# A change to a kernel

A Trainium2 kernel in Tile. Each change is traced through the code before it is run; then its result is given, and at the end why.

## The inputs

From the reference program:

~~~python
kernel_name = 'mk_conv_seq_d2_conv_nchw64_00641c'
def setup_inputs(seed: int = 0):
    np.random.seed(seed)
    _w = jnp.asarray
    def _rec_inputs():
        import jax
        import jax.numpy as jnp
        _gk = jax.random.key(seed)
        x = -0.0005207 + 1.001 * jax.random.normal(jax.random.fold_in(_gk, 1), (8, 64, 64, 64), jnp.float32)
        return x
    x = _rec_inputs()
    def _L0_conv_setup():
        import jax, jax.numpy as jnp
        import numpy as np
        B, C, H, W = (8, 64, 64, 64)
        C8 = C // 8
        key = jax.random.key(seed)
        ks = jax.random.split(key, 4)
        x = jax.random.normal(ks[0], (B, C, H, W), dtype=jnp.float32)
        Wf = jax.random.normal(ks[1], (C8, C), dtype=jnp.float32) * (1.0 / np.sqrt(C))
        Wg = jax.random.normal(ks[2], (C8, C), dtype=jnp.float32) * (1.0 / np.sqrt(C))
        Wh = jax.random.normal(ks[3], (C, C), dtype=jnp.float32) * (1.0 / np.sqrt(C))
        bf = jnp.zeros((C8,), dtype=jnp.float32)
        bg = jnp.zeros((C8,), dtype=jnp.float32)
        bh = jnp.zeros((C,), dtype=jnp.float32)
        return {'x': x, 'Wf': Wf, 'bf': bf, 'Wg': Wg, 'bg': bg, 'Wh': Wh, 'bh': bh}
    _L0_conv_all = _L0_conv_setup()
    _L0_conv_in = {k: v for k, v in _L0_conv_all.items() if k in ('Wf', 'bf', 'Wg', 'bg', 'Wh', 'bh', )}
    del _L0_conv_all
    def _L1_conv_setup():
        import jax, jax.numpy as jnp
        import numpy as np
        GROUPS = 8
        EPS = 1e-05
        def group_norm(x, gamma, beta):
            b, c, h, w = x.shape
            xg = x.reshape(b, GROUPS, c // GROUPS, h, w)
            mu = jnp.mean(xg, axis=(2, 3, 4), keepdims=True)
            var = jnp.mean((xg - mu) ** 2, axis=(2, 3, 4), keepdims=True)
            xn = ((xg - mu) * jax.lax.rsqrt(var + EPS)).reshape(b, c, h, w)
            return xn * gamma[None, :, None, None] + beta[None, :, None, None]
        key = jax.random.key(seed)
        ks = jax.random.split(key, 4)
        b, c, h, w = (4, 64, 64, 64)
        x = jax.random.normal(ks[0], (b, c, h, w), dtype=jnp.float32)
        gamma = jnp.ones((c,), dtype=jnp.float32)
        beta = jnp.zeros((c,), dtype=jnp.float32)
        w_qkv = jax.random.normal(ks[1], (3 * c, c), dtype=jnp.float32) * (1.0 / np.sqrt(c))
        b_qkv = jnp.zeros((3 * c,), dtype=jnp.float32)
        w_proj = jax.random.normal(ks[2], (c, c), dtype=jnp.float32) * (1.0 / np.sqrt(c))
        b_proj = jnp.zeros((c,), dtype=jnp.float32)
        return {'x': x, 'gamma': gamma, 'beta': beta, 'w_qkv': w_qkv, 'b_qkv': b_qkv, 'w_proj': w_proj, 'b_proj': b_proj}
    _L1_conv_all = _L1_conv_setup()
    _L1_conv_in = {k: v for k, v in _L1_conv_all.items() if k in ('gamma', 'beta', 'w_qkv', 'b_qkv', 'w_proj', 'b_proj', )}
    del _L1_conv_all
    return {
        "x": x,
        "L0_conv_Wf": _L0_conv_in["Wf"],
        "L0_conv_bf": _L0_conv_in["bf"],
        "L0_conv_Wg": _L0_conv_in["Wg"],
        "L0_conv_bg": _L0_conv_in["bg"],
        "L0_conv_Wh": _L0_conv_in["Wh"],
        "L0_conv_bh": _L0_conv_in["bh"],
        "L1_conv_gamma": _L1_conv_in["gamma"],
        "L1_conv_beta": _L1_conv_in["beta"],
        "L1_conv_w_qkv": _L1_conv_in["w_qkv"],
        "L1_conv_b_qkv": _L1_conv_in["b_qkv"],
        "L1_conv_w_proj": _L1_conv_in["w_proj"],
        "L1_conv_b_proj": _L1_conv_in["b_proj"],
    }
~~~

## The kernel

This version passes the check below.

~~~python
from contextlib import ExitStack
import concourse.bass as bass
import concourse.tile as tile
from concourse import mybir
from concourse.bass import ds, ts
from concourse.masks import make_identity
from concourse._compat import with_exitstack
F32 = mybir.dt.float32
I32 = mybir.dt.int32
AF = mybir.ActivationFunctionType
ALU = mybir.AluOpType
AX = mybir.AxisListType
PSUM = bass.MemoryType.PSUM
GROUPS = 8
EPS = 1e-5
CW = 512
P = 128
SUM_MIN = 1e-10
SUM_MAX = 1e18
def column(src):
    return src.rearrange("(c o) -> c o", o=1)
@with_exitstack
def kernel_body(
    ctx: ExitStack,
    tc: tile.TileContext,
    x: bass.AP,
    WfT: bass.AP,
    bf: bass.AP,
    WgT: bass.AP,
    bg: bass.AP,
    WhT: bass.AP,
    bh: bass.AP,
    gamma: bass.AP,
    beta: bass.AP,
    WqkvT: bass.AP,
    bqkv: bass.AP,
    WpT: bass.AP,
    bp: bass.AP,
    out: bass.AP,
):
    nc = tc.nc
    args = (x, WfT, bf, WgT, bg, WhT, bh, gamma, beta, WqkvT, bqkv, WpT, bp, out)
    flag = ctx.enter_context(tc.tile_pool(name="flag", bufs=1))
    n_bad = flag.tile([1, 1], I32, name="n_bad")
    fast_path(tc, n_bad, *args)
    reg = nc.values_load(n_bad[0:1, 0:1], min_val=0, max_val=P)
    with tc.If(reg > 0):
        general_path(tc, *args)
@with_exitstack
def fast_path(
    ctx, tc, n_bad, x, WfT, bf, WgT, bg, WhT, bh, gamma, beta, WqkvT, bqkv, WpT, bp, out
):
    nc = tc.nc
    B, C, N = x.shape
    C8 = WfT.shape[1]
    NH = N // 2
    NC = NH // CW
    NT = NH // P
    TPC = CW // P
    GS = C // GROUPS
    const = ctx.enter_context(tc.tile_pool(name="const", bufs=1))
    xpool = ctx.enter_context(tc.tile_pool(name="xpool", bufs=4))
    proj = ctx.enter_context(tc.tile_pool(name="proj", bufs=2))
    ppool = ctx.enter_context(tc.tile_pool(name="ppool", bufs=8))
    work = ctx.enter_context(tc.tile_pool(name="work", bufs=2))
    small = ctx.enter_context(tc.tile_pool(name="small", bufs=2))
    ps_s = ctx.enter_context(tc.tile_pool(name="ps_s", bufs=3, space=PSUM))
    ps_a = ctx.enter_context(tc.tile_pool(name="ps_a", bufs=2, space=PSUM))
    x_tiles = {}
    def load_x(b):
        t = xpool.tile([P, NH], F32, tag="x", name=f"x_{b}")
        for k in range(2):
            for h in range(2):
                nc.sync.dma_start(
                    t[ts(h, C), ts(k, NH // 2)], x[b, :, ds(h * NH + k * (NH // 2), NH // 2)]
                )
        x_tiles[b] = t
    def both(name, src):
        t = const.tile([P, 1], F32, name=name)
        for h in range(2):
            nc.gpsimd.dma_start(t[ts(h, C), :], column(src))
        return t
    def zeros(name):
        t = const.tile([P, P], F32, name=name)
        nc.vector.memset(t, 0.0)
        return t
    def diagonal(name, src):
        t = zeros(name)
        for h in range(2):
            nc.gpsimd.dma_start(t[ts(h, C), ts(h, C)], src)
        return t
    load_x(0)
    wf, wg = zeros("wf"), zeros("wg")
    fb = const.tile([P, 1], F32, name="fb")
    gb = const.tile([P, 1], F32, name="gb")
    nc.vector.memset(fb, 0.0)
    nc.vector.memset(gb, 0.0)
    for h in range(2):
        for p in range(2):
            r = 2 * h + p
            nc.sync.dma_start(wf[ts(h, C), ds(32 * r, C8)], WfT)
            nc.sync.dma_start(wg[ts(p, C), ds(32 * r, C8)], WgT)
            nc.scalar.dma_start(fb[ds(32 * r, C8), :], column(bf))
            nc.scalar.dma_start(gb[ds(32 * r, C8), :], column(bg))
    wh = diagonal("wh", WhT)
    hb = both("hb", bh)
    load_x(1)
    ident = const.tile([P, P], F32, name="ident")
    make_identity(nc, ident)
    ones = const.tile([P, C], F32, name="ones")
    nc.vector.memset(ones, 1.0)
    gavg = const.tile([P, 2, GROUPS, GS], F32, name="gavg")
    nc.gpsimd.memset(gavg, 0.5 / GS)
    for h in range(2):
        for half in range(2):
            rows = gavg[ts(half, C), h, :, :]
            nc.gpsimd.affine_select(
                out=rows, in_=rows, compare_op=ALU.is_ge, fill=0.0,
                base=0, pattern=[[-GS, GROUPS], [0, GS]], channel_multiplier=1,
            )
            nc.gpsimd.affine_select(
                out=rows, in_=rows, compare_op=ALU.is_ge, fill=0.0,
                base=GS - 1, pattern=[[GS, GROUPS], [0, GS]], channel_multiplier=-1,
            )
    gavg = gavg.rearrange("p h g s -> p (h g s)")
    stash = const.tile([P, CW], F32, name="stash")
    def layer1_constants():
        wq = diagonal("wq", WqkvT[:, 0:C])
        wk = const.tile([P, 2, C], F32, name="wk")
        for p in range(2):
            for h in range(2):
                nc.gpsimd.dma_start(wk[ts(p, C), h, :], WqkvT[:, C : 2 * C])
        wp = diagonal("wp", WpT)
        wv = const.tile([C, C], F32, name="wv")
        nc.gpsimd.dma_start(wv, WqkvT[:, 2 * C : 3 * C])
        qb = both("qb", bqkv[0:C])
        kb = both("kb", bqkv[C : 2 * C])
        vb = both("vb", bqkv[2 * C : 3 * C])
        pb = both("pb", bp)
        gam = both("gam", gamma)
        bet = both("bet", beta)
        t0 = ps_s.tile([P, 2, CW], F32, tag="s", name="c_ps0")
        nc.tensor.transpose(t0[:C, 0, 0:C], wv, ident[0:C, 0:C])
        wvt = const.tile([C, 2, C], F32, name="wvt")
        for h in range(2):
            nc.vector.tensor_copy(wvt[:, h, :], t0[:C, 0, 0:C])
        t1 = ps_s.tile([P, 2, CW], F32, tag="s", name="c_ps1")
        nc.tensor.matmul(
            t1[:, 0, 0:C], wvt.rearrange("m h c -> m (h c)"), wp[0:C, 0:C], start=True, stop=True
        )
        wvp = zeros("wvp")
        for h in range(2):
            nc.vector.tensor_copy(wvp[ts(h, C), ts(h, C)], t1[ts(h, C), 0, 0:C])
        t2 = ps_s.tile([P, 2, CW], F32, tag="s", name="c_ps2")
        nc.tensor.matmul(t2[:, 0, 0:1], wvp, bet, start=True, stop=False)
        nc.tensor.matmul(t2[:, 0, 0:1], wp, vb, start=False, stop=True)
        nc.tensor.matmul(t2[:, 1, 0:1], wq, bet, start=True, stop=True)
        pbe = const.tile([P, 1], F32, name="pbe")
        nc.vector.tensor_add(pbe, t2[:, 0, 0:1], pb)
        qbe = const.tile([P, 1], F32, name="qbe")
        nc.vector.tensor_add(qbe, t2[:, 1, 0:1], qb)
        t3 = ps_s.tile([P, 2, CW], F32, tag="s", name="c_ps3")
        nc.tensor.matmul(
            t3[:, 0, 0:1], wk[0:C, :, :].rearrange("m h c -> m (h c)"), bet[0:C, :],
            start=True, stop=True,
        )
        kbe = const.tile([P, 1], F32, name="kbe")
        nc.vector.tensor_add(kbe, t3[:, 0, 0:1], kb)
        return wq, wk, gam, wvp, pbe, qbe, kbe
    def values(vt, src, w, c, name):
        ps = ps_s.tile([P, 2, CW], F32, tag="s", name=name)
        for t in range(TPC):
            nc.tensor.matmul(ps[:, 0, ts(t, P)], src[:, ts(t, P)], w, start=True, stop=True)
        nc.vector.tensor_copy(
            vt[:, :, ts(c, TPC), :],
            ps[:, 0, :].rearrange("k (t p c) -> k p t c", p=2, c=C),
        )
    class Attention:
        def __init__(self, index, b):
            self.index, self.b, self.name = index, b, f"l{self.kind}_{b}"
        def softmax_sums(self, esum, c):
            n = f"{self.name}_{c}"
            z = ps_s.tile([P, 2, CW], F32, tag="s", name=f"z_{n}")
            for h in range(2):
                nc.tensor.matmul(z[ts(h, C), 0, :], ones, esum[:, h, :], start=True, stop=True)
            zs = work.tile([P, CW], F32, tag="zs", name=f"zs_{n}")
            nc.scalar.copy(zs, z[:, 0, :])
            r = work.tile([P, CW], F32, tag="r", name=f"r_{n}")
            nc.vector.reciprocal(r, zs)
            for h in range(2):
                row = (self.index * NC + c) * 2 + h
                nc.sync.dma_start(stash[row : row + 1, :], r[h * C : h * C + 1, :])
            return r
        def finish(self, acc, esum, c):
            n = f"{self.name}_{c}"
            r = self.softmax_sums(esum, c)
            o = work.tile([P, CW], F32, tag="o", name=f"o_{n}")
            nc.vector.tensor_mul(o, acc, r)
            self.residual(o, c)
    class Layer0(Attention):
        kind = 0
        scale = 1.0
        def before(self):
            self.f = proj.tile([P, NH], F32, tag="f", name=f"f_{self.name}")
            self.g = proj.tile([P, NH], F32, tag="g", name=f"g_{self.name}")
            self.vt = proj.tile([P, 2, NT, C], F32, tag="vt", name=f"vt_{self.name}")
            yield from (lambda c=c: self.project(c) for c in range(NC))
        def project(self, c):
            xc = x_tiles[self.b][:, ts(c, CW)]
            ps = ps_s.tile([P, 2, CW], F32, tag="s", name=f"fg_{self.name}_{c}")
            nc.tensor.matmul(ps[:, 0, :], wf, xc, start=True, stop=True)
            nc.tensor.matmul(ps[:, 1, :], wg, xc, start=True, stop=True)
            nc.scalar.activation(self.f[:, ts(c, CW)], ps[:, 0, :], AF.Identity, bias=fb)
            nc.scalar.activation(self.g[:, ts(c, CW)], ps[:, 1, :], AF.Identity, bias=gb)
            values(self.vt, xc, wh, c, f"h_{self.name}_{c}")
        def scores(self, ps_ap, t, p, h, c):
            rows = ds(32 * (2 * h + p), C8)
            nc.tensor.matmul(
                ps_ap, self.g[rows, ts(t, P)], self.f[rows, ts(c, CW)], start=True, stop=True
            )
        def residual(self, o, c):
            xc = x_tiles[self.b][:, ts(c, CW)]
            nc.vector.scalar_tensor_tensor(xc, o, hb, xc, op0=ALU.add, op1=ALU.add)
    class Layer1(Attention):
        kind = 1
        scale = C**-0.5
        def before(self):
            self.q = proj.tile([P, NH], F32, tag="q", name=f"q_{self.name}")
            self.k = proj.tile([P, 2, NH], F32, tag="k", name=f"k_{self.name}")
            self.vt = proj.tile([P, 2, NT, C], F32, tag="vt", name=f"vt_{self.name}")
            yield self.statistics
            yield from (lambda c=c: self.project(c) for c in range(NC))
        def statistics(self):
            n = self.name
            xt = x_tiles[self.b]
            st = small.tile([P, NC, nc.vector.BN_STATS_DIM], F32, tag="st", name=f"st_{n}")
            for c in range(NC):
                nc.vector.bn_stats(st[:, c, :], xt[:, ts(c, CW)])
            mv = small.tile([P, nc.vector.BN_AGGR_DIM], F32, tag="mv", name=f"mv_{n}")
            nc.vector.bn_aggr(mv, st)
            ps = ps_s.tile([P, 2, CW], F32, tag="s", name=f"gn_{n}")
            nc.tensor.matmul(ps[:, 0, 0:1], gavg, mv[:, 0:1], start=True, stop=True)
            self.mu = small.tile([P, 1], F32, tag="mu", name=f"mu_{n}")
            nc.vector.tensor_copy(self.mu, ps[:, 0, 0:1])
            d = small.tile([P, 1], F32, tag="d", name=f"d_{n}")
            nc.vector.tensor_sub(d, mv[:, 0:1], self.mu)
            v = small.tile([P, 1], F32, tag="v", name=f"v_{n}")
            nc.vector.scalar_tensor_tensor(v, d, d, mv[:, 1:2], op0=ALU.mult, op1=ALU.add)
            nc.tensor.matmul(ps[:, 1, 0:1], gavg, v, start=True, stop=True)
            sd = small.tile([P, 1], F32, tag="sd", name=f"sd_{n}")
            nc.vector.tensor_scalar_add(sd, ps[:, 1, 0:1], EPS)
            nc.scalar.activation(sd, sd, AF.Sqrt)
            rs = small.tile([P, 1], F32, tag="rs", name=f"rs_{n}")
            nc.vector.reciprocal(rs, sd)
            self.a = small.tile([P, 1], F32, tag="a", name=f"a_{n}")
            nc.vector.tensor_mul(self.a, rs, gam)
        def project(self, c):
            n = f"{self.name}_{c}"
            xn = work.tile([P, CW], F32, tag="xn", name=f"xn_{n}")
            nc.vector.tensor_scalar(
                xn, x_tiles[self.b][:, ts(c, CW)], self.mu, self.a,
                op0=ALU.subtract, op1=ALU.mult,
            )
            ps = ps_s.tile([P, 2, CW], F32, tag="s", name=f"k_{n}")
            for p in range(2):
                nc.tensor.matmul(
                    ps[:, p, :], wk[ts(p, C), :, :].rearrange("m h c -> m (h c)"),
                    xn[ts(p, C), :], start=True, stop=True,
                )
            nc.scalar.activation(self.k[:, :, ts(c, CW)], ps, AF.Identity, bias=kbe)
            ps = ps_s.tile([P, 2, CW], F32, tag="s", name=f"q_{n}")
            nc.tensor.matmul(ps[:, 0, :], wq, xn, start=True, stop=True)
            nc.scalar.activation(self.q[:, ts(c, CW)], ps[:, 0, :], AF.Identity, bias=qbe)
            values(self.vt, xn, wvp, c, f"v_{n}")
        def scores(self, ps_ap, t, p, h, c):
            nc.tensor.matmul(
                ps_ap, self.k[ts(h, C), p, ts(t, P)], self.q[ts(h, C), ts(c, CW)],
                start=True, stop=True,
            )
        def residual(self, o, c):
            y = work.tile([P, CW], F32, tag="y", name=f"y_{self.name}_{c}")
            nc.vector.scalar_tensor_tensor(
                y, o, pbe, x_tiles[self.b][:, ts(c, CW)], op0=ALU.add, op1=ALU.add
            )
            for h in range(2):
                nc.sync.dma_start(out[self.b, :, ds(h * NH + c * CW, CW)], y[ts(h, C), :])
    def attend(at, units):
        nsteps = NC * NT
        spread = nsteps - NT // 2
        done = 0
        late = None
        ready = None
        acc = esum = None
        def weigh(c, t, es):
            nonlocal acc, esum, late
            if t == 0:
                acc = ps_a.tile([P, CW], F32, tag="a", name=f"acc_{at.name}_{c}")
                esum = work.tile([P, 2, CW], F32, tag="esum", name=f"esum_{at.name}_{c}")
            for p in range(2):
                for h in range(2):
                    nc.tensor.matmul(
                        acc[ts(h, C), :], at.vt[:, p, t, :], es[p][:, h, :],
                        start=(t == 0 and p == 0), stop=(t == NT - 1 and p == 1),
                    )
            if t == 0:
                nc.vector.tensor_add(esum, es[0], es[1])
            else:
                for p in range(2):
                    nc.vector.tensor_add(esum, esum, es[p])
            if t == NT - 1:
                late = lambda a=acc, e=esum: at.finish(a, e, c)
        for s in range(nsteps):
            c, t = divmod(s, NT)
            pss = []
            for p in range(2):
                ps = ps_s.tile([P, 2, CW], F32, tag="s", name=f"s_{at.name}_{s}_{p}")
                for h in range(2):
                    at.scores(ps[:, h, :], t, p, h, c)
                pss.append(ps)
            es = []
            for p in range(2):
                e = ppool.tile([P, 2, CW], F32, tag="e", name=f"e_{at.name}_{s}_{p}")
                nc.scalar.activation(e, pss[p], AF.Exp, scale=at.scale)
                es.append(e)
            if ready is not None:
                weigh(*ready)
            ready = (c, t, es)
            while done < len(units) and done * spread < len(units) * (s + 1):
                units[done]()
                done += 1
            if late is not None and t == 2:
                late()
                late = None
        weigh(*ready)
        late()
        for u in units[done:]:
            u()
    order = [(0, 0)]
    for b in range(1, B):
        order += [(0, b), (1, b - 1)]
    order.append((1, B - 1))
    seq = [(Layer0 if l == 0 else Layer1)(i, b) for i, (l, b) in enumerate(order)]
    for u in seq[0].before():
        u()
    wq, wk, gam, wvp, pbe, qbe, kbe = layer1_constants()
    for i, at in enumerate(seq):
        if i + 2 < len(seq) and seq[i + 2].kind == 0 and seq[i + 2].b not in x_tiles:
            load_x(seq[i + 2].b)
        nxt = list(seq[i + 1].before()) if i + 1 < len(seq) else []
        attend(at, nxt)
    ok = work.tile([P, CW], F32, tag="ok", name="ok")
    nc.vector.tensor_scalar(ok, stash, 1.0 / SUM_MAX, None, op0=ALU.is_ge)
    nc.vector.scalar_tensor_tensor(ok, stash, 1.0 / SUM_MIN, ok, op0=ALU.is_le, op1=ALU.mult)
    least = small.tile([P, 1], F32, tag="least", name="least")
    nc.vector.tensor_reduce(least, ok, axis=AX.X, op=ALU.min)
    bad = small.tile([P, 1], F32, tag="bad", name="bad")
    nc.vector.tensor_scalar(bad, least, -1.0, 1.0, op0=ALU.mult, op1=ALU.add)
    ps = ps_s.tile([P, 2, CW], F32, tag="s", name="bad_ps")
    nc.tensor.matmul(ps[0:1, 0, 0:1], bad, ones[:, 0:1], start=True, stop=True)
    nc.vector.tensor_copy(n_bad, ps[0:1, 0, 0:1])
@with_exitstack
def general_path(
    ctx, tc, x, WfT, bf, WgT, bg, WhT, bh, gamma, beta, WqkvT, bqkv, WpT, bp, out
):
    nc = tc.nc
    B, C, N = x.shape
    C8 = WfT.shape[1]
    NT = N // P
    NC = N // CW
    GS = C // GROUPS
    NR = 4
    NH = N // 2
    const = ctx.enter_context(tc.tile_pool(name="g_const", bufs=1))
    xpool = ctx.enter_context(tc.tile_pool(name="g_xpool", bufs=1))
    ppool = ctx.enter_context(tc.tile_pool(name="g_ppool", bufs=3))
    work = ctx.enter_context(tc.tile_pool(name="g_work", bufs=2))
    small = ctx.enter_context(tc.tile_pool(name="g_small", bufs=2))
    ps_s = ctx.enter_context(tc.tile_pool(name="g_ps_s", bufs=3, space=PSUM))
    ps_a = ctx.enter_context(tc.tile_pool(name="g_ps_a", bufs=2, space=PSUM))
    wf = const.tile([C, P], F32, name="wf")
    wg = const.tile([C, P], F32, name="wg")
    fb = const.tile([P, 1], F32, name="fb")
    gb = const.tile([P, 1], F32, name="gb")
    for t in (wf, wg, fb, gb):
        nc.vector.memset(t, 0.0)
    for r in range(NR):
        nc.gpsimd.affine_select(
            out=gb, in_=gb, compare_op=ALU.not_equal, fill=1.0,
            base=-(32 * r + C8), pattern=[[0, 1]], channel_multiplier=1,
        )
    for r in range(NR):
        nc.sync.dma_start(wf[:, ds(32 * r, C8)], WfT)
        nc.sync.dma_start(wg[:, ds(32 * r, C8)], WgT)
        nc.sync.dma_start(fb[ds(32 * r, C8), :], column(bf))
        nc.sync.dma_start(gb[ds(32 * r, C8), :], column(bg))
    wh = const.tile([C, C], F32, name="wh")
    nc.sync.dma_start(wh, WhT)
    wq = const.tile([C, P], F32, name="wq")
    wk = const.tile([C, P], F32, name="wk")
    wv = const.tile([C, C], F32, name="wv")
    wp = const.tile([C, C], F32, name="wp")
    qb = const.tile([P, 1], F32, name="qb")
    kb = const.tile([P, 1], F32, name="kb")
    vb = const.tile([C, 1], F32, name="vb")
    pb = const.tile([C, 1], F32, name="pb")
    hb = const.tile([C, 1], F32, name="hb")
    gam = const.tile([C, 1], F32, name="gam")
    bet = const.tile([C, 1], F32, name="bet")
    for r in range(2):
        nc.sync.dma_start(wq[:, ts(r, C)], WqkvT[:, 0:C])
        nc.sync.dma_start(wk[:, ts(r, C)], WqkvT[:, C : 2 * C])
        nc.sync.dma_start(qb[ts(r, C), :], column(bqkv[0:C]))
        nc.sync.dma_start(kb[ts(r, C), :], column(bqkv[C : 2 * C]))
    nc.sync.dma_start(wv, WqkvT[:, 2 * C : 3 * C])
    nc.sync.dma_start(wp, WpT)
    nc.sync.dma_start(vb, column(bqkv[2 * C : 3 * C]))
    nc.sync.dma_start(pb, column(bp))
    nc.sync.dma_start(hb, column(bh))
    nc.sync.dma_start(gam, column(gamma))
    nc.sync.dma_start(bet, column(beta))
    ident = const.tile([P, P], F32, name="ident")
    make_identity(nc, ident)
    gavg = const.tile([C, GROUPS, GS], F32, name="gavg")
    nc.gpsimd.memset(gavg, 1.0 / GS)
    nc.gpsimd.affine_select(
        out=gavg, in_=gavg, compare_op=ALU.is_ge, fill=0.0,
        base=0, pattern=[[-GS, GROUPS], [0, GS]], channel_multiplier=1,
    )
    nc.gpsimd.affine_select(
        out=gavg, in_=gavg, compare_op=ALU.is_ge, fill=0.0,
        base=GS - 1, pattern=[[GS, GROUPS], [0, GS]], channel_multiplier=-1,
    )
    gavg = gavg.rearrange("p g s -> p (g s)")
    pbe = const.tile([C, 1], F32, name="pbe")
    t0 = ps_s.tile([P, 2, CW], F32, tag="s", name="pbe_ps")
    nc.tensor.matmul(t0[:C, 0, 0:1], wp, vb, start=True, stop=True)
    nc.vector.tensor_add(pbe, t0[:C, 0, 0:1], pb)
    f_sb = const.tile([P, N], F32, name="f_sb")
    g_sb = const.tile([P, N // NR], F32, name="g_sb")
    q_sb = const.tile([C + 1, N], F32, name="q_sb")
    k_sb = const.tile([C + 1, N], F32, name="k_sb")
    q_hi = const.tile([P, N], F32, name="q_hi")
    k_hi = const.tile([P, NH], F32, name="k_hi")
    nc.gpsimd.memset(k_sb[C : C + 1, :], 1.0)
    vts = []
    for i in range(2):
        t = const.tile([P, NT, P], F32, name=f"vt_{i}")
        nc.gpsimd.memset(t[:, :, C:P], 1.0)
        vts.append(t)
    def values_t(vt, src, w, c, name):
        ps = ps_s.tile([P, 2, CW], F32, tag="s", name=name)
        for t in range(CW // P):
            nc.tensor.matmul(ps[:, 0, ts(t, C)], src[:, ts(t, P)], w, start=True, stop=True)
        nc.vector.tensor_copy(
            vt[:, ds(c * (CW // P), CW // P), 0:C],
            ps[:, 0, 0 : (CW // P) * C].rearrange("p (t c) -> p t c", c=C),
        )
    def shift_rows(mx, rows, name):
        negm = small.tile([P, NT], F32, tag="negm", name=f"negm_{name}")
        nc.vector.tensor_reduce(negm, mx, axis=AX.X, op=ALU.max, negate=True)
        ps = ps_s.tile([P, 2, CW], F32, tag="s", name=f"negm_ps_{name}")
        nc.tensor.transpose(ps[:NT, 0, 0:P], negm, ident)
        row = small.tile([NT, P], F32, tag="negr", name=f"negr_{name}")
        nc.vector.tensor_copy(row, ps[:NT, 0, 0:P])
        for r in rows:
            nc.sync.dma_start(r.rearrange("o (t p) -> o t p", p=P), row)
    def normalised(acc, name):
        rden = work.tile([C, CW], F32, tag="rden", name=f"rden_{name}")
        nc.vector.reciprocal(rden, acc[C:P, :])
        o = work.tile([C, CW], F32, tag="o", name=f"o_{name}")
        nc.vector.tensor_mul(o, acc[0:C, :], rden)
        return o
    class Layer0:
        kind = 0
        scale = 1.0
        def __init__(self, xt, vt):
            self.x, self.vt, self.name = xt, vt, "g0"
            self.chunks = [0, 2, 4, 6, 1, 3, 5, 7]
            self.keys = [
                ((2 * h) * (NT // NR) + t, (2 * h + 1) * (NT // NR) + t)
                for t in range(NT // NR)
                for h in range(NR // 2)
            ]
        def before(self):
            self.mx = small.tile([P, NT, NC // 2], F32, tag="mx", name=f"mx_{self.name}")
            yield from (lambda c=c: self.project(c) for c in range(NC))
            yield from (
                lambda i=i, k=k: self.piece(i, k) for i in range(NT) for k in range(NC // 2)
            )
            rows = [f_sb[ds(32 * r + C8, 1), :] for r in range(NR)]
            yield lambda: shift_rows(self.mx, rows, self.name)
        def project(self, c):
            xc = self.x[:, ts(c, CW)]
            ps = ps_s.tile([P, 2, CW], F32, tag="s", name=f"fg_{self.name}_{c}")
            nc.tensor.matmul(ps[:, 0, :], wf, xc, start=True, stop=True)
            nc.tensor.matmul(ps[:, 1, :], wg, xc, start=True, stop=True)
            nc.scalar.activation(f_sb[:, ts(c, CW)], ps[:, 0, :], AF.Identity, bias=fb)
            r = c // 2
            nc.vector.tensor_scalar_add(
                g_sb[ts(r, 32), ts(c % 2, CW)], ps[ts(r, 32), 1, :], gb[ts(r, 32), :]
            )
            values_t(self.vt, xc, wh, c, f"h_{self.name}_{c}")
        def piece(self, i, k):
            ps = ps_s.tile([P, 2, CW], F32, tag="s", name=f"p1_{self.name}_{i}_{k}")
            for h in range(2):
                c = self.chunks[2 * k + h]
                rows = ds(32 * (c // 2), C8)
                nc.tensor.matmul(
                    ps[:, h, :], f_sb[rows, ts(i, P)], g_sb[rows, ts(c % 2, CW)],
                    start=True, stop=True,
                )
            nc.vector.tensor_reduce(self.mx[:, i, k : k + 1], ps, axis=AX.XY, op=ALU.max)
        def scores(self, ps_ap, j, ib):
            r, t = divmod(j, NT // NR)
            rows = ds(32 * r, C8 + 1)
            nc.tensor.matmul(
                ps_ap, g_sb[rows, ts(t, P)], f_sb[rows, ts(ib, CW)], start=True, stop=True
            )
        def finish(self, acc, ib):
            o = normalised(acc, f"{self.name}_{ib}")
            xc = self.x[:, ts(ib, CW)]
            nc.vector.scalar_tensor_tensor(xc, o, hb, xc, op0=ALU.add, op1=ALU.add)
            return None
    class Layer1:
        kind = 1
        scale = C**-0.5
        keys = [(2 * p, 2 * p + 1) for p in range(NT // 2)]
        def __init__(self, xt, vt, out):
            self.x, self.vt, self.out, self.name = xt, vt, out, "g1"
        def before(self):
            self.mx = small.tile([P, NT, NC // 2], F32, tag="mx", name=f"mx_{self.name}")
            yield self.statistics
            yield from (lambda c=c: self.project(c) for c in range(NC))
            yield from (
                lambda i=i, k=k: self.piece(i, k) for i in range(NT) for k in range(NC // 2)
            )
            yield lambda: shift_rows(self.mx, [q_sb[C : C + 1, :]], self.name)
        def statistics(self):
            n = self.name
            xt = self.x
            st = small.tile([C, NC, nc.vector.BN_STATS_DIM], F32, tag="st", name=f"st_{n}")
            for c in range(NC):
                nc.vector.bn_stats(st[:, c, :], xt[:, ts(c, CW)])
            mv = small.tile([C, nc.vector.BN_AGGR_DIM], F32, tag="mv", name=f"mv_{n}")
            nc.vector.bn_aggr(mv, st)
            ps = ps_s.tile([P, 2, CW], F32, tag="s", name=f"gn_{n}")
            nc.tensor.matmul(ps[:C, 0, 0:1], gavg, mv[:, 0:1], start=True, stop=True)
            self.mu = small.tile([C, 1], F32, tag="mu", name=f"mu_{n}")
            nc.vector.tensor_copy(self.mu, ps[:C, 0, 0:1])
            d = small.tile([C, 1], F32, tag="d", name=f"d_{n}")
            nc.vector.tensor_sub(d, mv[:, 0:1], self.mu)
            v = small.tile([C, 1], F32, tag="v", name=f"v_{n}")
            nc.vector.scalar_tensor_tensor(v, d, d, mv[:, 1:2], op0=ALU.mult, op1=ALU.add)
            nc.tensor.matmul(ps[:C, 1, 0:1], gavg, v, start=True, stop=True)
            sd = small.tile([C, 1], F32, tag="sd", name=f"sd_{n}")
            nc.vector.tensor_scalar_add(sd, ps[:C, 1, 0:1], EPS)
            nc.scalar.activation(sd, sd, AF.Sqrt)
            rs = small.tile([C, 1], F32, tag="rs", name=f"rs_{n}")
            nc.vector.reciprocal(rs, sd)
            self.a = small.tile([C, 1], F32, tag="a", name=f"a_{n}")
            nc.vector.tensor_mul(self.a, rs, gam)
        def project(self, c):
            n = f"{self.name}_{c}"
            xn = work.tile([C, CW], F32, tag="xn", name=f"xn_{n}")
            nc.vector.tensor_scalar(
                xn, self.x[:, ts(c, CW)], self.mu, self.a,
                op0=ALU.subtract, op1=ALU.mult,
            )
            nc.vector.tensor_scalar_add(xn, xn, bet)
            ps = ps_s.tile([P, 2, CW], F32, tag="s", name=f"qk_{n}")
            nc.tensor.matmul(ps[:, 0, :], wq, xn, start=True, stop=True)
            nc.tensor.matmul(ps[:, 1, :], wk, xn, start=True, stop=True)
            nc.scalar.activation(
                q_sb[0:C, ts(c, CW)], ps[0:C, 0, :], AF.Identity, bias=qb[0:C, :]
            )
            nc.vector.tensor_scalar_add(q_hi[C:P, ts(c, CW)], ps[C:P, 0, :], qb[C:P, :])
            nc.scalar.activation(
                k_sb[0:C, ts(c, CW)], ps[0:C, 1, :], AF.Identity, bias=kb[0:C, :]
            )
            if c >= NC // 2:
                nc.vector.tensor_scalar_add(
                    k_hi[C:P, ts(c - NC // 2, CW)], ps[C:P, 1, :], kb[C:P, :]
                )
            values_t(self.vt, xn, wv, c, f"v_{n}")
        def piece(self, i, k):
            ps = ps_s.tile([P, 2, CW], F32, tag="s", name=f"p1_{self.name}_{i}_{k}")
            nc.tensor.matmul(
                ps[:, 0, :], q_sb[0:C, ts(i, P)], k_sb[0:C, ts(k, CW)], start=True, stop=True
            )
            nc.tensor.matmul(
                ps[:, 1, :], q_hi[C:P, ts(i, P)], k_hi[C:P, ts(k, CW)], start=True, stop=True
            )
            nc.vector.tensor_reduce(self.mx[:, i, k : k + 1], ps, axis=AX.XY, op=ALU.max)
        def scores(self, ps_ap, j, ib):
            nc.tensor.matmul(
                ps_ap, k_sb[:, ts(j, P)], q_sb[:, ts(ib, CW)], start=True, stop=True
            )
        def finish(self, acc, ib):
            o = normalised(acc, f"{self.name}_{ib}")
            def projection():
                n = f"{self.name}_{ib}"
                ps = ps_s.tile([P, 2, CW], F32, tag="s", name=f"pr_{n}")
                nc.tensor.matmul(ps[:C, 0, :], wp, o, start=True, stop=True)
                y = work.tile([C, CW], F32, tag="y", name=f"y_{n}")
                nc.vector.scalar_tensor_tensor(
                    y, ps[:C, 0, :], pbe, self.x[:, ts(ib, CW)],
                    op0=ALU.add, op1=ALU.add,
                )
                nc.sync.dma_start(self.out[:, ts(ib, CW)], y)
            return projection
    def pass_two(at):
        late = None
        ready = None
        acc = None
        def weigh(ib, p, e):
            nonlocal acc, late
            if p == 0:
                acc = ps_a.tile([P, CW], F32, tag="a", name=f"acc_{at.name}_{ib}")
            last = len(at.keys) - 1
            for h in range(2):
                nc.tensor.matmul(
                    acc, at.vt[:, at.keys[p][h], :], e[:, h, :],
                    start=(p == 0 and h == 0), stop=(p == last and h == 1),
                )
            if p == last:
                late = at.finish(acc, ib)
        for s in range(NC * len(at.keys)):
            ib, p = divmod(s, len(at.keys))
            ps = ps_s.tile([P, 2, CW], F32, tag="s", name=f"p2_{at.name}_{s}")
            for h in range(2):
                at.scores(ps[:, h, :], at.keys[p][h], ib)
            e = ppool.tile([P, 2, CW], F32, tag="e", name=f"e_{at.name}_{s}")
            nc.scalar.activation(e, ps, AF.Exp, scale=at.scale)
            if ready is not None:
                weigh(*ready)
            ready = (ib, p, e)
            if late is not None and p == 5:
                late()
                late = None
        weigh(*ready)
        if late is not None:
            late()
    with tc.For_i(0, B) as b:
        xt = xpool.tile([C, N], F32, tag="x", name="g_x")
        nc.sync.dma_start(xt, x[ds(b, 1), :, :].rearrange("o c n -> (o c) n"))
        for at in (
            Layer0(xt, vts[0]),
            Layer1(xt, vts[1], out[ds(b, 1), :, :].rearrange("o c n -> (o c) n")),
        ):
            for u in at.before():
                u()
            pass_two(at)
def kernel(**inputs):
    import numpy as _np
    import concourse.bacc as _bacc
    import concourse.tile as _tile
    from concourse import mybir as _mybir
    from concourse.bass_utils import run_bass_kernel_spmd as _run
    a = {n: _np.asarray(v) for n, v in inputs.items()}
    b, c, h, w = a["x"].shape
    laid = [
        ("x", a["x"].reshape(b, c, h * w)),
        ("WfT", a["L0_conv_Wf"].T),
        ("bf", a["L0_conv_bf"]),
        ("WgT", a["L0_conv_Wg"].T),
        ("bg", a["L0_conv_bg"]),
        ("WhT", a["L0_conv_Wh"].T),
        ("bh", a["L0_conv_bh"]),
        ("gamma", a["L1_conv_gamma"]),
        ("beta", a["L1_conv_beta"]),
        ("WqkvT", a["L1_conv_w_qkv"].T),
        ("bqkv", a["L1_conv_b_qkv"]),
        ("WpT", a["L1_conv_w_proj"].T),
        ("bp", a["L1_conv_b_proj"]),
    ]
    nc = _bacc.Bacc("TRN2", target_bir_lowering=False, num_devices=1)
    arrays, args = {}, []
    for name, v in laid:
        v = _np.ascontiguousarray(v)
        arrays[f"in_{name}_dram"] = v
        args.append(
            nc.dram_tensor(
                f"in_{name}_dram", v.shape, _mybir.dt.from_np(v.dtype), kind="ExternalInput"
            ).ap()
        )
    args.append(
        nc.dram_tensor("out_0_dram", (b, c, h * w), F32, kind="ExternalOutput").ap()
    )
    with _tile.TileContext(nc) as tc:
        kernel_body(tc, *args)
    r = _run(nc, [arrays], core_ids=[0])
    return r.results[0]["out_0_dram"].reshape(b, c, h, w)
~~~

## The check

Each version is built for the chip and then run in the instruction-level simulator with its race detector on. The run must end, and the outputs must be finite and agree with the reference within bounds. A version can fail by a data race, a semaphore race, a deadlock, NaN or inf, wrong values, a read of memory that it has not written, or a refusal by the build. The simulator fills memory that was never written with NaN and refuses most reads of bytes that still belong to an earlier tile. Tile gives a tile its slot at its first write; tiles of one tag take their slots in the order in which the code first writes them, while other ready work may be reordered; a deadlock over slots is found when the kernel is built.

## Change 1, to the kernel above

~~~diff
--- before.py
+++ after.py
@@ -6,6 +6,7 @@
 from concourse.masks import make_identity
 from concourse._compat import with_exitstack
 F32 = mybir.dt.float32
+F32R = mybir.dt.float32r
 I32 = mybir.dt.int32
 AF = mybir.ActivationFunctionType
 ALU = mybir.AluOpType
@@ -61,9 +62,10 @@
     const = ctx.enter_context(tc.tile_pool(name="const", bufs=1))
     xpool = ctx.enter_context(tc.tile_pool(name="xpool", bufs=4))
     proj = ctx.enter_context(tc.tile_pool(name="proj", bufs=2))
-    ppool = ctx.enter_context(tc.tile_pool(name="ppool", bufs=8))
+    ppool = ctx.enter_context(tc.tile_pool(name="ppool", bufs=7))
     work = ctx.enter_context(tc.tile_pool(name="work", bufs=2))
     small = ctx.enter_context(tc.tile_pool(name="small", bufs=2))
+    dram = ctx.enter_context(tc.tile_pool(name="dram", bufs=1, space=bass.MemoryType.DRAM))
     ps_s = ctx.enter_context(tc.tile_pool(name="ps_s", bufs=3, space=PSUM))
     ps_a = ctx.enter_context(tc.tile_pool(name="ps_a", bufs=2, space=PSUM))
     x_tiles = {}
@@ -93,15 +95,24 @@
     wf, wg = zeros("wf"), zeros("wg")
     fb = const.tile([P, 1], F32, name="fb")
     gb = const.tile([P, 1], F32, name="gb")
-    nc.vector.memset(fb, 0.0)
-    nc.vector.memset(gb, 0.0)
+    lane = const.tile([P, 1], I32, name="lane")
+    nc.gpsimd.iota(lane, pattern=[[0, 1]], base=0, channel_multiplier=1)
+    def low_rows(name, bit):
+        hit = const.tile([P, 1], I32, name=f"{name}_bit")
+        nc.vector.tensor_single_scalar(hit, lane, bit, op=ALU.bitwise_and)
+        t = const.tile([P, 1], F32, name=name)
+        nc.vector.tensor_scalar(t, hit, -1.0 / bit, None, op0=ALU.mult)
+        return t
+    fmask, gmask = low_rows("fmask", 2 * C8), low_rows("gmask", C8)
     for h in range(2):
         for p in range(2):
             r = 2 * h + p
-            nc.sync.dma_start(wf[ts(h, C), ds(32 * r, C8)], WfT)
-            nc.sync.dma_start(wg[ts(p, C), ds(32 * r, C8)], WgT)
-            nc.scalar.dma_start(fb[ds(32 * r, C8), :], column(bf))
-            nc.scalar.dma_start(gb[ds(32 * r, C8), :], column(bg))
+            for j in range(4):
+                rows = ds(32 * r + C8 * j, C8)
+                nc.sync.dma_start(wf[ts(h, C), rows], WfT)
+                nc.scalar.dma_start(wg[ts(p, C), rows], WgT)
+                nc.gpsimd.dma_start(fb[rows, :], column(bf))
+                nc.gpsimd.dma_start(gb[rows, :], column(bg))
     wh = diagonal("wh", WhT)
     hb = both("hb", bh)
     load_x(1)
@@ -123,7 +134,10 @@
                 base=GS - 1, pattern=[[GS, GROUPS], [0, GS]], channel_multiplier=-1,
             )
     gavg = gavg.rearrange("p h g s -> p (h g s)")
-    stash = const.tile([P, CW], F32, name="stash")
+    stash = const.tile([P, 2 * B * NC * 2 * CW // P], F32, name="stash")
+    recips = [
+        dram.tile([P, 2 * CW // P], F32, name=f"recips_{i}") for i in range(2 * B * NC)
+    ]
     def layer1_constants():
         wq = diagonal("wq", WqkvT[:, 0:C])
         wk = const.tile([P, 2, C], F32, name="wk")
@@ -178,31 +192,40 @@
     class Attention:
         def __init__(self, index, b):
             self.index, self.b, self.name = index, b, f"l{self.kind}_{b}"
-        def softmax_sums(self, esum, c):
-            n = f"{self.name}_{c}"
-            z = ps_s.tile([P, 2, CW], F32, tag="s", name=f"z_{n}")
-            for h in range(2):
-                nc.tensor.matmul(z[ts(h, C), 0, :], ones, esum[:, h, :], start=True, stop=True)
-            zs = work.tile([P, CW], F32, tag="zs", name=f"zs_{n}")
-            nc.scalar.copy(zs, z[:, 0, :])
-            r = work.tile([P, CW], F32, tag="r", name=f"r_{n}")
-            nc.vector.reciprocal(r, zs)
-            for h in range(2):
-                row = (self.index * NC + c) * 2 + h
-                nc.sync.dma_start(stash[row : row + 1, :], r[h * C : h * C + 1, :])
-            return r
         def finish(self, acc, esum, c):
             n = f"{self.name}_{c}"
-            r = self.softmax_sums(esum, c)
-            o = work.tile([P, CW], F32, tag="o", name=f"o_{n}")
-            nc.vector.tensor_mul(o, acc, r)
-            self.residual(o, c)
+            raw = self.total(acc, n)
+            zt = small.tile([P, 2 * CW // P], F32, tag="zt", name=f"zt_{n}")
+            r = work.tile([P, CW], F32, tag="r", name=f"r_{n}")
+            def sums():
+                z = ps_s.tile([P, 2, CW], F32, tag="s", name=f"z_{n}")
+                for h in range(2):
+                    nc.tensor.matmul(
+                        z[ts(h, C), 0, :], ones, esum[:, h, :], start=True, stop=True
+                    )
+                zs = work.tile([P, CW], F32, tag="zs", name=f"zs_{n}")
+                nc.scalar.copy(zs, z[:, 0, :])
+                for h in range(2):
+                    nc.sync.dma_start(zt[ts(h, C), :], zs[h * C : h * C + 1, :])
+            def reciprocals():
+                dealt = recips[self.index * NC + c]
+                rt = stash[:, ts(self.index * NC + c, 2 * CW // P)]
+                nc.vector.reciprocal(rt, zt)
+                nc.sync.dma_start(dealt, rt)
+                for h in range(2):
+                    row = dealt[ts(h, C), :].rearrange("p e -> (p e)")
+                    nc.sync.dma_start(r[ts(h, C), :], row.partition_broadcast(C))
+            def result():
+                nc.vector.tensor_mul(raw, raw, r)
+                self.residual(raw, c)
+            return [(2, sums), (4, reciprocals), (8, result)]
     class Layer0(Attention):
         kind = 0
+        banks = 1
         scale = 1.0
         def before(self):
-            self.f = proj.tile([P, NH], F32, tag="f", name=f"f_{self.name}")
-            self.g = proj.tile([P, NH], F32, tag="g", name=f"g_{self.name}")
+            fg = proj.tile([P, 2, NH], F32R, tag="kfg", name=f"fg_{self.name}")
+            self.f, self.g = fg[:, 0, :], fg[:, 1, :]
             self.vt = proj.tile([P, 2, NT, C], F32, tag="vt", name=f"vt_{self.name}")
             yield from (lambda c=c: self.project(c) for c in range(NC))
         def project(self, c):
@@ -210,23 +233,41 @@
             ps = ps_s.tile([P, 2, CW], F32, tag="s", name=f"fg_{self.name}_{c}")
             nc.tensor.matmul(ps[:, 0, :], wf, xc, start=True, stop=True)
             nc.tensor.matmul(ps[:, 1, :], wg, xc, start=True, stop=True)
-            nc.scalar.activation(self.f[:, ts(c, CW)], ps[:, 0, :], AF.Identity, bias=fb)
-            nc.scalar.activation(self.g[:, ts(c, CW)], ps[:, 1, :], AF.Identity, bias=gb)
+            for i, (dst, bias, mask) in enumerate(((self.f, fb, fmask), (self.g, gb, gmask))):
+                n = f"{i}_{self.name}_{c}"
+                full = work.tile([P, CW], F32, tag="full", name=f"full{n}")
+                nc.scalar.activation(full, ps[:, i, :], AF.Identity, bias=bias)
+                high = work.tile([P, CW], F32R, tag="high", name=f"high{n}")
+                nc.vector.tensor_copy(high, full)
+                nc.vector.scalar_tensor_tensor(
+                    dst[:, ts(c, CW)], high.bitcast(F32), mask, full,
+                    op0=ALU.mult, op1=ALU.add,
+                )
             values(self.vt, xc, wh, c, f"h_{self.name}_{c}")
         def scores(self, ps_ap, t, p, h, c):
-            rows = ds(32 * (2 * h + p), C8)
+            rows = ts(2 * h + p, 32)
             nc.tensor.matmul(
                 ps_ap, self.g[rows, ts(t, P)], self.f[rows, ts(c, CW)], start=True, stop=True
             )
+        def weigh(self, acc, e, t, p, start, stop):
+            for h in range(2):
+                nc.tensor.matmul(
+                    acc[0][ts(h, C), :], self.vt[:, p, t, :], e[:, h, :], start=start, stop=stop
+                )
+        def total(self, acc, n):
+            raw = work.tile([P, CW], F32, tag="raw", name=f"raw_{n}")
+            nc.scalar.copy(raw, acc[0])
+            return raw
         def residual(self, o, c):
             xc = x_tiles[self.b][:, ts(c, CW)]
             nc.vector.scalar_tensor_tensor(xc, o, hb, xc, op0=ALU.add, op1=ALU.add)
     class Layer1(Attention):
         kind = 1
+        banks = 2
         scale = C**-0.5
         def before(self):
-            self.q = proj.tile([P, NH], F32, tag="q", name=f"q_{self.name}")
-            self.k = proj.tile([P, 2, NH], F32, tag="k", name=f"k_{self.name}")
+            self.q = proj.tile([P, NH], F32, tag="q", bufs=1, name=f"q_{self.name}")
+            self.k = proj.tile([P, 2, NH], F32, tag="kfg", name=f"k_{self.name}")
             self.vt = proj.tile([P, 2, NT, C], F32, tag="vt", name=f"vt_{self.name}")
             yield self.statistics
             yield from (lambda c=c: self.project(c) for c in range(NC))
@@ -273,42 +314,60 @@
             nc.scalar.activation(self.q[:, ts(c, CW)], ps[:, 0, :], AF.Identity, bias=qbe)
             values(self.vt, xn, wvp, c, f"v_{n}")
         def scores(self, ps_ap, t, p, h, c):
-            nc.tensor.matmul(
-                ps_ap, self.k[ts(h, C), p, ts(t, P)], self.q[ts(h, C), ts(c, CW)],
-                start=True, stop=True,
-            )
-        def residual(self, o, c):
-            y = work.tile([P, CW], F32, tag="y", name=f"y_{self.name}_{c}")
-            nc.vector.scalar_tensor_tensor(
-                y, o, pbe, x_tiles[self.b][:, ts(c, CW)], op0=ALU.add, op1=ALU.add
-            )
-            for h in range(2):
-                nc.sync.dma_start(out[self.b, :, ds(h * NH + c * CW, CW)], y[ts(h, C), :])
-    def attend(at, units):
-        nsteps = NC * NT
-        spread = nsteps - NT // 2
-        done = 0
-        late = None
-        ready = None
-        acc = esum = None
-        def weigh(c, t, es):
-            nonlocal acc, esum, late
-            if t == 0:
-                acc = ps_a.tile([P, CW], F32, tag="a", name=f"acc_{at.name}_{c}")
-                esum = work.tile([P, 2, CW], F32, tag="esum", name=f"esum_{at.name}_{c}")
-            for p in range(2):
+            for m in range(2):
+                nc.tensor.matmul(
+                    ps_ap[ts(m, C), :], self.k[ts(h, C), p, ds(t * P + m * C, C)],
+                    self.q[ts(h, C), ts(c, CW)], start=True, stop=True,
+                )
+        def weigh(self, acc, e, t, p, start, stop):
+            for m in range(2):
                 for h in range(2):
                     nc.tensor.matmul(
-                        acc[ts(h, C), :], at.vt[:, p, t, :], es[p][:, h, :],
-                        start=(t == 0 and p == 0), stop=(t == NT - 1 and p == 1),
+                        acc[m][ts(h, C), :], self.vt[ts(m, C), p, t, :], e[ts(m, C), h, :],
+                        start=start, stop=stop,
                     )
+        def total(self, acc, n):
+            part = work.tile([P, CW], F32, tag="part", name=f"part_{n}")
+            nc.scalar.copy(part, acc[0])
+            raw = work.tile([P, CW], F32, tag="raw", name=f"raw_{n}")
+            nc.vector.tensor_add(raw, acc[1], part)
+            return raw
+        def residual(self, o, c):
+            nc.vector.scalar_tensor_tensor(
+                o, o, pbe, x_tiles[self.b][:, ts(c, CW)], op0=ALU.add, op1=ALU.add
+            )
+            for h in range(2):
+                nc.sync.dma_start(out[self.b, :, ds(h * NH + c * CW, CW)], o[ts(h, C), :])
+    step = 0
+    pending = []
+    def run_due(now):
+        while pending and pending[0][0] <= now:
+            pending.pop(0)[1]()
+    def attend(at, units):
+        nonlocal step
+        nsteps = NC * NT
+        first_unit = 10
+        spread = nsteps - NT // 2 - first_unit
+        done = 0
+        ready = None
+        acc = esum = first = None
+        def weigh(c, t, e):
+            nonlocal acc, esum, first
             if t == 0:
-                nc.vector.tensor_add(esum, es[0], es[1])
+                acc = [
+                    ps_a.tile([P, CW], F32, tag="a", name=f"acc_{at.name}_{c}_{m}")
+                    for m in range(at.banks)
+                ]
+                esum = work.tile([P, 2, 2, CW], F32, tag="esum", name=f"esum_{at.name}_{c}")
+            for p in range(2):
+                at.weigh(acc, e[:, p], t, p, t == 0 and p == 0, t == NT - 1 and p == 1)
+            if t == 0:
+                first = e
             else:
-                for p in range(2):
-                    nc.vector.tensor_add(esum, esum, es[p])
+                nc.vector.tensor_add(esum, first if t == 1 else esum, e)
             if t == NT - 1:
-                late = lambda a=acc, e=esum: at.finish(a, e, c)
+                nc.vector.tensor_add(esum[:, 0], esum[:, 0], esum[:, 1])
+                pending.extend((step + n, w) for n, w in at.finish(acc, esum[:, 0], c))
         for s in range(nsteps):
             c, t = divmod(s, NT)
             pss = []
@@ -317,22 +376,18 @@
                 for h in range(2):
                     at.scores(ps[:, h, :], t, p, h, c)
                 pss.append(ps)
-            es = []
+            e = ppool.tile([P, 2, 2, CW], F32, tag="e", name=f"e_{at.name}_{s}")
             for p in range(2):
-                e = ppool.tile([P, 2, CW], F32, tag="e", name=f"e_{at.name}_{s}_{p}")
-                nc.scalar.activation(e, pss[p], AF.Exp, scale=at.scale)
-                es.append(e)
+                nc.scalar.activation(e[:, p], pss[p], AF.Exp, scale=at.scale)
             if ready is not None:
                 weigh(*ready)
-            ready = (c, t, es)
-            while done < len(units) and done * spread < len(units) * (s + 1):
+            ready = (c, t, e)
+            while done < len(units) and done * spread < len(units) * (s + 1 - first_unit):
                 units[done]()
                 done += 1
-            if late is not None and t == 2:
-                late()
-                late = None
+            step += 1
+            run_due(step)
         weigh(*ready)
-        late()
         for u in units[done:]:
             u()
     order = [(0, 0)]
@@ -348,7 +403,8 @@
             load_x(seq[i + 2].b)
         nxt = list(seq[i + 1].before()) if i + 1 < len(seq) else []
         attend(at, nxt)
-    ok = work.tile([P, CW], F32, tag="ok", name="ok")
+    run_due(step + NT)
+    ok = work.tile(list(stash.shape), F32, tag="raw", name="ok")
     nc.vector.tensor_scalar(ok, stash, 1.0 / SUM_MAX, None, op0=ALU.is_ge)
     nc.vector.scalar_tensor_tensor(ok, stash, 1.0 / SUM_MIN, ok, op0=ALU.is_le, op1=ALU.mult)
     least = small.tile([P, 1], F32, tag="least", name="least")
~~~

### Trace

1. The diff, hunk by hunk.
 - `F32R` name added.
 - `ppool` bufs 8 to 7; DRAM pool `dram` added.
 - `fb`/`gb` memsets removed. `lane`, `fmask` and `gmask` are built. `wf`, `wg`, `fb` and `gb` are filled in four copies of 8 per 32-group.
 - `stash` becomes `[P, 512]` by formula; 64 DRAM tiles `recips_i` of `[128, 8]`.
 - `finish` returns three delayed pieces, with tags `zt`, `r`, `zs`, `raw` and `s`.
 - Layer 0: `f` and `g` share one F32R tile of tag `kfg`; tags `full` and `high` are new.
 - Layer 1: `q` gets `bufs=1`; `k` moves to tag `kfg`; scores and weighing are split by `m` over two `acc` banks.
 - `attend`: one `e` tile per step, a four-block `esum`, a global `step`, `pending`, `first_unit = 10`.
 - The tail: `run_due(step + NT)`, and `ok` on tag `raw`.

2. Space per partition. x takes 32 KiB. `proj` takes `kfg` 2 x 16, `vt` 2 x 8 and `q` 8, so 56 KiB. `ppool` takes 7 x 8 = 56 KiB. `work` takes seven 2 KiB tags twice, 28 KiB, plus `esum` 2 x 8 = 16, so 44 KiB. These make 188 KiB; constants are near 8 KiB and `small` near 1 KiB. About 197 KiB stands against the roughly 208 KiB the Trainium skill gives for SBUF after the descriptor scratch. PSUM: 3 x 2 banks plus 2 makes 8.

3. Who writes `fb`, with its memset gone? For r = 0..3 and j = 0..3 the rows `32 * r + 8 * j` run 0..127 in eights, so all 128 rows are written by DMA before the activation reads them. The same holds for `gb` and for the columns of `wf` and `wg`, which are also zeroed.

4. Are the split operands right? `fmask` is -1 where lane bit 16 is set (j = 2, 3); `gmask` is -1 where bit 8 is set (j = 1, 3). A row holds either the rounded value (mask 0) or `full - high`. The four j give high·high, high·low, low·high and low·low, so 32 contracted rows sum to the full product. Both matmul operands are F32R. The values are plausible.

5. The reciprocal route. `zs` row h·64 holds 512 sums, dealt to `zt[ts(h, 64), :]` as 64 x 8. `rt` is stash columns 8i..8i+7, i = index·4 + c, from 0 to 63, so all 512 columns are written. `dealt` is written, then each half is read as 512 values broadcast to 64 partitions. The DRAM tile comes from a Tile pool, so the write and read are tracked as a dependency.

6. PSUM banks under row tiling. In `Layer1.weigh`, row half m writes only `acc[m]`, each its own tile and bank. In `scores`, row half h writes bank h of the tile, with m choosing the partition half. The Trainium skill on PSUM warns that different row tiles may not write one bank at once; here each row half has its own bank.

7. Is the residual of Layer 0 late for the statistics of Layer 1? The last chunk of attention i finishes after its loop with `step` = 64(i+1), so `result` is due at 64(i+1)+8. It runs at the end of s = 7 of the next attention. The first unit needs `0 < s - 9` scaled, so it runs at s = 10. The x chunk is updated before it is read in code order.

8. Slots of `kfg` and `vt`. Attention i reads one slot; the units of i+1 write the other, last read by attention i-1, whose weighing is complete in code before. Two buffers suffice for any neighbour pair.

9. Slots of `q`, now one. Question: do two Layer 1 attentions ever stand next to each other? `order` is (0,0), then for b = 1..7 the pair (0,b),(1,b-1), then `order.append((1, B - 1))`. Index 1 is (0,1), 2 is (1,0), 3 is (0,2), 4 is (1,1). For indices 2 and 4, `q` of 4 is written by units in `attend(seq[3])`, after all scores of 2. At the end, 13 is (0,7), 14 is (1,6) and 15 is (1,7). Indices 14 and 15 are both Layer 1. The units of 15 run inside `attend(seq[14])`.

10. When do those units run? There are five: `statistics` and four `project`. `spread` = 64 - 8 - 10 = 46, and unit d runs at the first s with 46d < 5(s - 9): d = 0 at s = 10, d = 1 at 19, d = 2 at 28, d = 3 at 37, d = 4 at 46. At s = 19 `project(0)` has `nc.scalar.activation(self.q[:, ts(c, CW)], ps[:, 0, :], ...)`, the first write to `q_l1_7`. Its slot is held by `q_l1_6`, which `scores` of steps 20..63 still reads: the last chunk, `ts(3, CW)`, is read in steps 48..63.

11. Can reordering get past it? That activation must wait until every score of steps up to 63 is done. If ScalarE kept code order, the `Exp` of step 20 would stand behind it. Suppose instead that the later exponentials move ahead. The `q` PSUM tile of tag `s`, already filled by `wq`, keeps one of three slots. The `v` tile and later scores go on with two. At s = 28 the `q` tile of `project(1)` takes a second slot and is held too. The steps 29..37 go through the third slot. At s = 37 `project(2)` passes its `k` tile, then its `q` tile takes the third slot.

12. Now the `v` tile of `project(2)` and the score tiles of steps 38..63 have no slot, and they are first written after that `q` tile because one tag keeps code order. The three holders wait for `q_l1_6` to be released; its release waits for scores 38..63; these wait for an `s` slot. The cycle closes even with the most favourable reordering.

13. Remaining tags. `raw` and `r` have two buffers and live under one 16-step chunk, and `ok` on `raw` fits at `[P, 512]`. `run_due(step + 16)` covers the largest delay, 8. Two `acc` tiles per Layer 1 chunk are emptied by `total` before the next chunk writes. No other cycle appears.

14. Weighing. Values, masks, stash coverage and bank use hold on the printed lines. The single `q` buffer meets two consecutive Layer 1 attentions at indices 14 and 15, and this closes a slot cycle on every schedule. The forecast is a deadlock, found over slots when the kernel is built.

Verdict before the run: it deadlocks (chance of passing: 4 in 100).

### Result

The version deadlocked.

~~~text
DeadlockException: Deadlock detected!
Tile q_l1_7_18363 (needed by I-18859, InstActivation from kernel.py::314) is waiting for a slot of tag 'q' of pool 'proj' (bufs=1); all of that tag's slots are held by q_l1_6_17303.
Tile v_l1_7_2_19314 (needed by I-19315, InstMatmult from kernel.py::187) is waiting for a slot of tag 's' of pool 'ps_s' (bufs=3); all of that tag's slots are held by q_l1_7_0_18857, q_l1_7_1_19078, q_l1_7_2_19311.
If the tiles on a line above must be live at the same time, raise bufs= for their tag or give some of them another tag.
  line 745, in kernel: with _tile.TileContext(nc) as tc:
~~~

## Trying a fix

Steps 9 to 12 found this: `q_l1_7` waits for the one slot of tag `q`, held by `q_l1_6`, while `q_l1_7_0`, `q_l1_7_1` and `q_l1_7_2` hold all three `s` slots and block `v_l1_7_2`. Both `q` tiles must live together, so `bufs=1` must go.

~~~diff
--- before.py
+++ after.py
@@ -267,5 +267,5 @@
         scale = C**-0.5
         def before(self):
-            self.q = proj.tile([P, NH], F32, tag="q", bufs=1, name=f"q_{self.name}")
+            self.q = proj.tile([P, NH], F32, tag="q", name=f"q_{self.name}")
             self.k = proj.tile([P, 2, NH], F32, tag="kfg", name=f"k_{self.name}")
             self.vt = proj.tile([P, 2, NT, C], F32, tag="vt", name=f"vt_{self.name}")
~~~

Without `bufs=1`, tag `q` takes the two buffers of `proj`, so `q_l1_7` is written beside `q_l1_6` and the `s` tiles drain. The price is 8 KiB per partition: about 197 becomes about 205 KiB against roughly 208 KiB usable, so a refusal for space is the main risk. The tags `kfg`, `vt`, `raw` and `e` show no second cycle; a fault hidden behind the build remains possible. Chance of passing: 85 in 100.

The patched version passed the check.

The run confirms that two `q` slots remove the deadlock and that the larger total was accepted; the patched version was not run on a chip. The patch cures the fault. It gives up 8 KiB of the 40 KiB per partition that the change saves in `proj`, which held 96 KiB before the change and 56 KiB after it. "Both `q` tiles must live together" is too strong: running the units of `l1_7` after the loop of `l1_6` could keep one slot, at the price of that overlap, which no run tested.

## Why change 1 failed

The rule is that tiles of one tag are first written in code order, and a tile whose tag has no free slot waits for a release; the check states the order, and the message shows the wait. One `q` slot suffices while the layers alternate, but `order.append((1, B - 1))` puts (1, 7) directly after (1, 6). Before the change the two `q` buffers of `proj` protected that pair.

On a chip. The build stops while the instructions are being ordered, so no program exists and nothing reaches a chip.

The trace in hindsight. The forecast was right, by the real cause. Steps 9 to 12 decided it: the two adjacent Layer 1 attentions, the unit times 19, 28 and 37, and the three held slots.

Step 6 holds for Layer 1, the only layer whose `scores` has `m`, but it leaves out Layer 0, whose `scores` uses row groups `ts(2 * h + p, 32)`, four of them, not halves. There too each (h, p) has its own bank, since p chooses the PSUM tile and h the bank.

The result settles the doubt of step 11 about reordering. The values of steps 4 and 5 are supported by the patched version, which keeps those lines and passed.

To carry over. When a change cuts a tile's `bufs` because two kinds of work alternate, list the whole order to its last entries for two neighbours of the same kind, and follow which shared PSUM slots the blocked copy keeps held.
